# A change to a kernel

A Trainium2 kernel in Tile. Each change is traced through the code before it is run; then its result is given, and at the end why.

## The kernel

This version passes the check below. Parts that the changes do not touch are left out, as marked.

~~~python
import math
from contextlib import ExitStack
import concourse.bass as bass
import concourse.tile as tile
from concourse import mybir
# ... lines 6 to 11 stand in the diff
ALU = mybir.AluOpType
AX = mybir.AxisListType
PSUM = bass.MemoryType.PSUM
P = 128
PACK = 8
BITS = 4
MAXQ = 15
# ... lines 19 to 45 stand in the diff
    D = wo.shape[0]
    INTER = g_qw.shape[1]
    NTOK = B * S
    TB = 512
    NB = NTOK // TB
    TPB = TB // P
    KC = H // P
    FC = (INTER + P - 1) // P
    NCB = (INTER + CB - 1) // CB
    FPB = CB // P
    QT = S // P
    BPS = S // TB
# ... lines 58 to 74 stand in the diff
        w = min(CB, INTER - n * CB)
        for kc in range(KC):
# ... lines 77 to 83 stand in the diff
    bo_sb = const.tile([P, H], F32, tag="bo", name="bo_sb")
    bqk_sb = const.tile([P, 2], F32, tag="bqk", name="bqk_sb")
    bv_sb = const.tile([P, D], F32, tag="bv", name="bv_sb")
    def norm_t(blk):
        mv = small.tile([P, TPB, 2], F32, tag="mv", name=f"mv_{blk}")
        for i in range(TPB):
            st = small.tile([P, 6], F32, tag="st", name=f"st_{blk}_{i}")
            nc.vector.bn_stats(st, xt[blk * TPB + i])
            nc.vector.bn_aggr(mv[:, i, :], st)
        ve = small.tile([P, TPB], F32, tag="ve", name=f"ve_{blk}")
        nc.vector.tensor_scalar(ve, mv[:, :, 1], EPS, None, ALU.add)
        sd = small.tile([P, TPB], F32, tag="sd", name=f"sd_{blk}")
        nc.scalar.activation(sd, ve, AF.Sqrt)
        r0 = small.tile([P, TPB], F32, tag="r0", name=f"r0_{blk}")
        nc.vector.reciprocal(r0, sd)
        t = small.tile([P, TPB], F32, tag="t", name=f"t_{blk}")
        nc.vector.tensor_mul(t, r0, r0)
        nc.vector.tensor_mul(t, t, ve)
        nc.vector.tensor_scalar(t, t, -0.5, 1.5, ALU.mult, ALU.add)
        r = small.tile([P, TPB], F32, tag="r", name=f"r_{blk}")
        nc.vector.tensor_mul(r, r0, t)
        xnT = xnp.tile([P, KC, TB], F32, tag="xnT", name=f"xnT_{blk}")
        for i in range(TPB):
            xn = xnp.tile([P, H], F32, tag="xn", name=f"xn_{blk}_{i}")
            nc.vector.tensor_scalar(
                xn, xt[blk * TPB + i], mv[:, i, 0:1], r[:, i : i + 1], ALU.subtract, ALU.mult
            )
            pt = ps_tr.tile([P, KC, P], F32, tag="tr", name=f"pt_{blk}_{i}")
            for kc in range(KC):
                nc.tensor.transpose(pt[:, kc, :], xn[:, kc * P : (kc + 1) * P], ident)
            nc.vector.tensor_copy(xnT[:, :, i * P : (i + 1) * P], pt)
        return xnT
    def gate_up(blk, xnT, dq=None):
        for fc in range(FC):
            w = fw(fc)
            n, c = fc // FPB, (fc % FPB) * P
            gu = ps_mm.tile([P, 2 * TB], F32, tag="mm", name=f"gu_{blk}_{fc}")
            for half, wt in ((0, wg), (1, wu)):
                for kc in range(KC):
                    nc.tensor.matmul(
                        gu[:w, half * TB : (half + 1) * TB],
                        wt[kc, n][:, c : c + w],
                        xnT[:, kc, :],
                        start=(kc == 0),
                        stop=(kc == KC - 1),
                    )
                if dq is not None:
                    dq(fc, half)
            sg = xnp.tile([P, TB], F32, tag="sg", name=f"sg_{blk}_{fc}")
            nc.scalar.activation(sg[:w], gu[:w, 0:TB], AF.Silu)
            nc.vector.tensor_mul(hT[fc][:w], sg[:w], gu[:w, TB : 2 * TB])
    def down(blk, store):
        for i in range(TPB):
            t = blk * TPB + i
            po = ps_acc.tile([P, H], F32, tag="acc", name=f"po_{blk}_{i}")
            for fc in range(FC):
                w = fw(fc)
                nc.tensor.matmul(
                    po,
                    hT[fc][:w, i * P : (i + 1) * P],
                    wd[fc][:w],
                    start=(fc == 0),
                    stop=(fc == FC - 1),
                )
            nc.vector.scalar_tensor_tensor(xt[t], po, 0.5, xt[t], ALU.mult, ALU.add)
            if store:
                nc.sync.dma_start(of[t * P : (t + 1) * P, :], xt[t])
# ... lines 151 to 163 stand in the diff
            gno = prep.tile([NP, 1], I32, tag="gno", name="gno")
            gnf = prep.tile([NP, 1], F32, tag="gnf", name="gnf")
            ng = prep.tile([NP, 1], F32, tag="ng", name="ng")
            ng1 = prep.tile([NP, 1], F32, tag="ng1", name="ng1")
            nc.vector.memset(idx, 0)
            nc.vector.memset(qz, 0)
            nc.gpsimd.memset(s_all, 0.0)
            nc.gpsimd.memset(gno, -1)
            nc.gpsimd.memset(ng, float(NG["g"]))
            nc.gpsimd.memset(ng[64:NP], float(NG["d"]))
            for p0, sc, zz, ix in GW.values():
                G, K = sc.shape[0], ix.shape[0]
                nc.sync.dma_start(idx[p0 : p0 + G, :K], ix.partition_broadcast(G))
                nc.sync.dma_start(qz[p0 : p0 + G, : zz.shape[1]], zz)
                nc.sync.dma_start(s_all[p0 : p0 + G, : sc.shape[1]], sc)
                nc.gpsimd.iota(gno[p0 : p0 + G], pattern=[[0, 1]], base=0, channel_multiplier=1)
            nc.vector.tensor_copy(gnf, gno)
            nc.vector.tensor_scalar(ng1, ng, -1.0, None, ALU.add)
            nc.gpsimd.iota(sh, pattern=[[0, 1]], base=0, channel_multiplier=1)
            nc.vector.tensor_scalar(sh, sh, PACK - 1, 2, ALU.bitwise_and, ALU.logical_shift_left)
            nc.vector.tensor_scalar(neg, idx, 0.0, ng, ALU.is_lt, ALU.mult)
            nc.vector.tensor_tensor(oh, idx, neg, ALU.add)
            nc.vector.tensor_scalar(oh, oh, 0.0, ng1, ALU.max, ALU.min)
            nc.vector.tensor_scalar(oh, oh, gnf, None, ALU.is_equal)
            nc.vector.tensor_copy(ohb, oh)
            zi = idx.rearrange("g (c j) -> g c j", j=PACK)
            for j in range(PACK):
                nc.vector.tensor_scalar(
# ... lines 192 to 199 stand in the diff
            qw = qws[which]
            ncol = qw.shape[1]
# ... lines 202 to 215 stand in the diff
            ps = ps_tr.tile([P, CB], F32, tag="tr", name=f"ps_{nm}")
            pz = ps_acc.tile([P, CB], F32, tag="acc", name=f"pz_{nm}")
            krow = slice(kc * P, kc * P + rows)
            nc.tensor.matmul(
                pz[:rows, :w], ohb[p0 : p0 + G, krow], z_all[p0 : p0 + G, c0 : c0 + w], start=True, stop=True
            )
# ... lines 222 to 228 stand in the diff
            return [
                lambda which=which, kc=kc, wt=wt: dequant(which, kc, n * CB, wt[kc, n])
                for which, wt in (("g", wg), ("u", wu))
                for kc in range(KC)
            ]
# ... lines 234 to 241 stand in the diff
            for j, work in enumerate(todo):
                slot = (n - 1) * FPB * 2 + j * FPB * 2 // len(todo)
                slots.setdefault(slot, []).append(work)
        for fc in range(FC):
            slots.setdefault(2 * fc + 1, []).append(lambda fc=fc: dequant("d", fc, 0, wd[fc]))
        def dq_slot(fc, half):
            for work in slots.get(2 * fc + half, []):
                work()
        gate_up(0, xnT, dq_slot)
        nc.sync.dma_start(wqkv_sb, wqkv.rearrange("(kc p) f -> p kc f", p=P))
        nc.sync.dma_start(wo_sb, wo)
        nc.sync.dma_start(bo_sb, bo.partition_broadcast(P))
        nc.sync.dma_start(bv_sb, bqkv[2 * D : 3 * D].partition_broadcast(P))
        nc.sync.dma_start(bqk_sb, bqkv[0 : 2 * D].rearrange("(t p) -> p t", p=P))
    att_x = {}
    for blk in range(NB):
        if blk:
            gate_up(blk, xnT)
        if blk + 1 < NB:
            xnT = norm_t(blk + 1)
        else:
# ... lines 263 to 269 stand in the diff
            for j in range(BPS):
                xa = att_x[b0 + j]
                for nm, col, dst in (("q", 0, qT), ("k", 1, kT)):
                    pq = ps_acc.tile([P, TB], F32, tag="acc", name=f"p{nm}_{b}_{j}")
                    for kc in range(KC):
                        nc.tensor.matmul(
                            pq,
                            wqkv_sb[:, kc, col * D : (col + 1) * D],
                            xa[:, kc, :],
                            start=(kc == 0),
                            stop=(kc == KC - 1),
                        )
                    tt = att.tile([P, TB], F32, tag=f"{nm}{j}", name=f"{nm}T_{b}_{j}")
                    nc.vector.tensor_scalar(tt, pq, bqk_sb[:, col : col + 1], None, ALU.add)
                    dst.append(tt)
                pv = ps_acc.tile([P, TPB, D], F32, tag="acc", name=f"pv_{b}_{j}")
                for i in range(TPB):
                    for kc in range(KC):
                        nc.tensor.matmul(
                            pv[:, i, :],
                            xa[:, kc, i * P : (i + 1) * P],
                            wqkv_sb[:, kc, 2 * D : 3 * D],
                            start=(kc == 0),
                            stop=(kc == KC - 1),
# ... lines 294 to 298 left out
            def scores(i):
                sc = ps_mm.tile([P, S], F32, tag="mm", name=f"sc_{b}_{i}")
# ... lines 301 to 305 left out
                mx = small.tile([P, 1], F32, tag="mx", name=f"mx_{b}_{i}")
                nc.vector.tensor_reduce(mx, sc, AX.X, ALU.max)
                nmx = small.tile([P, 1], F32, tag="nmx", name=f"nmx_{b}_{i}")
                nc.vector.tensor_scalar(nmx, mx, -ISD, None, ALU.mult)
                pr = attp.tile([P, S], F32, tag="pr", name=f"pr_{b}_{i}")
                sm = small.tile([P, 1], F32, tag="sm", name=f"sm_{b}_{i}")
                nc.scalar.activation(pr, sc, AF.Exp, bias=nmx, scale=ISD, accum_out=sm)
                rs = small.tile([P, 1], F32, tag="rs", name=f"rs_{b}_{i}", bufs=QT)
                nc.vector.reciprocal(rs, sm)
                xi = xt[b * QT + i]
                nc.gpsimd.tensor_tensor(xi, xi, bo_sb, ALU.add)
                return pr, rs
            def probs_t(i, pr):
                c = (i % TPB) * P
                for g in range(QT // 4):
                    pt = ps_tr.tile([P, 4, P], F32, tag="tr", name=f"ppt_{b}_{i}_{g}")
                    for kk in range(4):
                        kt = 4 * g + kk
# ... lines 324 to 328 left out
            def attend(j, rss):
                po = ps_acc.tile([P, TB], F32, tag="acc", name=f"pav_{b}_{j}")
                for kt in range(QT):
                    nc.tensor.matmul(
# ... lines 333 to 336 left out
                        stop=(kt == QT - 1),
                    )
                oT = attp.tile([P, TB], F32, tag="oT", name=f"oT_{b}_{j}")
                nc.vector.tensor_copy(oT, po)
                for i in range(TPB):
                    t = b * QT + j * TPB + i
                    pw = ps_acc.tile([P, H], F32, tag="acc", name=f"pw_{b}_{j}_{i}")
                    nc.tensor.matmul(pw, oT[:, i * P : (i + 1) * P], wo_sb, start=True, stop=True)
                    nc.vector.scalar_tensor_tensor(xt[t], pw, rss[i], xt[t], ALU.mult, ALU.add)
            state = {}
            for i in range(QT + 1):
                if i < QT:
                    state[i] = scores(i)
                if i == 2:
                    if b + 1 < B:
                        for j in range(BPS):
                            att_x[b0 + BPS + j] = norm_t(b0 + BPS + j)
                    else:
                        xnT = norm_t(0)
                if i > 0:
                    probs_t(i - 1, state[i - 1][0])
                    if i % TPB == 0:
                        attend(i // TPB - 1, [state[m][1] for m in range(i - TPB, i)])
    for blk in range(NB):
        gate_up(blk, xnT)
# ... lines 362 to 367 stand in the diff
    "L0_ffn_up_qweight", "L0_ffn_up_scales", "L0_ffn_up_qzeros", "L0_ffn_up_g_idx",
    "L0_ffn_down_qweight", "L0_ffn_down_scales", "L0_ffn_down_qzeros", "L0_ffn_down_g_idx",
]
_OUTS = [((2, 1024, 512), "float32")]
def kernel(**inputs):
    import numpy as _np
    import concourse.bacc as _bacc
    import concourse.tile as _tile
    from concourse import mybir as _mybir
    from concourse.bass_utils import run_bass_kernel_spmd as _run
    nc = _bacc.Bacc("TRN2", target_bir_lowering=False, num_devices=1)
    arrays, args = {}, []
    for name in _INS:
        a = _np.ascontiguousarray(inputs[name])
        arrays[f"in_{name}_dram"] = a
        args.append(nc.dram_tensor(f"in_{name}_dram", a.shape, _mybir.dt.from_np(a.dtype), kind="ExternalInput").ap())
    for i, (shape, dtype) in enumerate(_OUTS):
        dt = _mybir.dt.from_np(_np.dtype(dtype))
        args.append(nc.dram_tensor(f"out_{i}_dram", shape, dt, kind="ExternalOutput").ap())
    with _tile.TileContext(nc) as tc:
        macaron_block(tc, *args)
# ... lines 389 to 391 left out
~~~

## The check

Each version is built for the chip and then run in the instruction-level simulator with its race detector on. The run must end, and the outputs must be finite and agree with the reference within bounds. A version can fail by a data race, a semaphore race, a deadlock, NaN or inf, wrong values, a read of memory that it has not written, or a refusal by the build. The simulator fills memory that was never written with NaN and refuses most reads of bytes that still belong to an earlier tile. Tile gives a tile its slot at its first write; tiles of one tag take their slots in the order in which the code first writes them, while other ready work may be reordered; a deadlock over slots is found when the kernel is built. The race detector takes semaphore waits and drains, with what follows from them, as order. Queue order serves between TensorE's matmuls and transposes, except in the row-tile case below; on another engine it does not order a compute instruction's write after an earlier compute instruction's read, whatever the distance. It also counts as data races, when nothing orders them, two engines on one PSUM bank and 32-partition quadrant, reads included; two matmuls from different row tiles of one tiling mode into one bank and quadrant; and two Pool instructions in which different Q7 cores both read or both write the same 16 partitions, the cores being counted from each operand's start partition. A wait on an engine's compute instruction covers its earlier compute instructions. Most reads of SBUF or PSUM bytes last written under another tensor's name are refused, padding included.

## Change 1, to the kernel above

~~~diff
--- before.py
+++ after.py
@@ -6,6 +6,7 @@
 from concourse.masks import make_identity
 from concourse._compat import with_exitstack
 F32 = mybir.dt.float32
+F16 = mybir.dt.float16
 BF16 = mybir.dt.bfloat16
 I32 = mybir.dt.int32
 AF = mybir.ActivationFunctionType
@@ -19,27 +20,9 @@
 EPS = 1e-5
 CB = 512
 @with_exitstack
-def macaron_block(
-    ctx: ExitStack,
-    tc: tile.TileContext,
-    x: bass.AP,
-    wqkv: bass.AP,
-    bqkv: bass.AP,
-    wo: bass.AP,
-    bo: bass.AP,
-    g_qw: bass.AP,
-    g_sc: bass.AP,
-    g_qz: bass.AP,
-    g_idx: bass.AP,
-    u_qw: bass.AP,
-    u_sc: bass.AP,
-    u_qz: bass.AP,
-    u_idx: bass.AP,
-    d_qw: bass.AP,
-    d_sc: bass.AP,
-    d_qz: bass.AP,
-    d_idx: bass.AP,
-    out: bass.AP,
+def general_block(
+    ctx: ExitStack, tc, x, wqkv, bqkv, wo, bo, g_qw, g_sc, g_qz, g_idx, u_qw, u_sc, u_qz, u_idx,
+    d_qw, d_sc, d_qz, d_idx, out, xt, ident,
 ):
     nc = tc.nc
     B, S, H = x.shape
@@ -58,17 +41,13 @@
     ISD = 1.0 / math.sqrt(D)
     def fw(fc):
         return min(P, INTER - fc * P)
-    xf = x.flatten_outer_dims()
     of = out.flatten_outer_dims()
-    const = ctx.enter_context(tc.tile_pool(name="const", bufs=1))
-    xnp = ctx.enter_context(tc.tile_pool(name="xnp", bufs=2))
-    small = ctx.enter_context(tc.tile_pool(name="small", bufs=4))
-    ps_mm = ctx.enter_context(tc.tile_pool(name="ps_mm", bufs=2, space=PSUM))
-    ps_acc = ctx.enter_context(tc.tile_pool(name="ps_acc", bufs=2, space=PSUM))
-    ps_tr = ctx.enter_context(tc.tile_pool(name="ps_tr", bufs=2, space=PSUM))
-    ident = const.tile([P, P], F32, tag="ident", name="ident")
-    make_identity(nc, ident)
-    xt = [const.tile([P, H], F32, tag=f"x{i}", name=f"x{i}") for i in range(NTOK // P)]
+    const = ctx.enter_context(tc.tile_pool(name="g_const", bufs=1))
+    xnp = ctx.enter_context(tc.tile_pool(name="g_xnp", bufs=2))
+    small = ctx.enter_context(tc.tile_pool(name="g_small", bufs=4))
+    ps_mm = ctx.enter_context(tc.tile_pool(name="g_ps_mm", bufs=2, space=PSUM))
+    ps_acc = ctx.enter_context(tc.tile_pool(name="g_ps_acc", bufs=2, space=PSUM))
+    ps_tr = ctx.enter_context(tc.tile_pool(name="g_ps_tr", bufs=2, space=PSUM))
     wg = {}
     wu = {}
     for n in range(NCB):
@@ -77,7 +56,9 @@
             wg[kc, n] = const.tile([P, w], F32, tag=f"wg{kc}_{n}", name=f"wg{kc}_{n}")
             wu[kc, n] = const.tile([P, w], F32, tag=f"wu{kc}_{n}", name=f"wu{kc}_{n}")
     wd = [const.tile([P, H], F32, tag=f"wd{fc}", name=f"wd{fc}") for fc in range(FC)]
-    hG = [const.tile([P, 4, TB], F32, tag=f"hG{g}", name=f"hG{g}") for g in range((FC + 3) // 4)]
+    hG = [
+        const.tile([P, min(4, FC - 4 * g), TB], F32, tag=f"hG{g}", name=f"hG{g}") for g in range((FC + 3) // 4)
+    ]
     hT = [hG[fc // 4][:, fc % 4, :] for fc in range(FC)]
     wqkv_sb = const.tile([P, KC, 3 * D], F32, tag="wqkv", name="wqkv_sb")
     wo_sb = const.tile([P, H], F32, tag="wo", name="wo_sb")
@@ -151,13 +132,13 @@
     GW = {"g": (0, g_sc, g_qz, g_idx), "u": (32, u_sc, u_qz, u_idx), "d": (64, d_sc, d_qz, d_idx)}
     NG = {k: v[1].shape[0] for k, v in GW.items()}
     NP = 64 + NG["d"]
-    with tc.tile_pool(name="dqc", bufs=1) as dqc, tc.tile_pool(name="dqp", bufs=2) as dqp:
+    with tc.tile_pool(name="g_dqc", bufs=1) as dqc, tc.tile_pool(name="g_dqp", bufs=2) as dqp:
         s_all = dqc.tile([NP, INTER], F32, tag="s_all", name="s_all")
         z_all = dqc.tile([NP, INTER], BF16, tag="z_all", name="z_all")
         oh = dqc.tile([NP, INTER], F32, tag="oh", name="oh")
         ohb = dqc.tile([NP, INTER], BF16, tag="ohb", name="ohb")
         sh = dqc.tile([P, 1], I32, tag="sh", name="sh")
-        with tc.tile_pool(name="prep", bufs=1) as prep:
+        with tc.tile_pool(name="g_prep", bufs=1) as prep:
             qz = prep.tile([NP, INTER // PACK], I32, tag="qz", name="qz")
             idx = prep.tile([NP, INTER], I32, tag="idx", name="idx")
             neg = prep.tile([NP, INTER], F32, tag="neg", name="neg")
@@ -192,8 +173,6 @@
                     zi[:, :, j], qz, BITS * j, MAXQ, ALU.logical_shift_right, ALU.bitwise_and
                 )
             nc.vector.tensor_scalar(z_all, idx, 1.0, None, ALU.add)
-        for i in range(TPB):
-            nc.sync.dma_start(xt[i], xf[i * P : (i + 1) * P, :])
         qws = {"g": g_qw, "u": u_qw, "d": d_qw}
         def dequant(which, kc, c0, dest):
             p0, G = GW[which][0], NG[which]
@@ -202,14 +181,14 @@
             rows = min(P, qw.shape[0] * PACK - kc * P)
             w = dest.shape[1]
             nm = f"{which}_{kc}_{c0}"
-            raw = dqp.tile([P, CB], I32, tag="raw", name=f"raw_{nm}", bufs=4)
+            raw = dqp.tile([P, CB], I32, tag="raw", name=f"raw_{nm}", bufs=2)
             src = bass.AP(
                 tensor=qw.tensor,
                 offset=qw.offset + kc * (P // PACK) * ncol + c0,
                 ap=[[ncol, rows // PACK], [0, PACK], [1, w]],
             )
             nc.sync.dma_start(raw[:rows, :w], src)
-            q = dqp.tile([P, CB], I32, tag="q", name=f"q_{nm}")
+            q = dqp.tile([P, CB], I32, tag="q", name=f"q_{nm}", bufs=1)
             nc.vector.tensor_scalar(
                 q[:rows, :w], raw[:rows, :w], sh[:rows], MAXQ, ALU.logical_shift_right, ALU.bitwise_and
             )
@@ -222,7 +201,7 @@
             nc.tensor.matmul(
                 ps[:rows, :w], oh[p0 : p0 + G, krow], s_all[p0 : p0 + G, c0 : c0 + w], start=True, stop=True
             )
-            qd = dqp.tile([P, CB], F32, tag="qd", name=f"qd_{nm}")
+            qd = dqp.tile([P, CB], F32, tag="qd", name=f"qd_{nm}", bufs=1)
             nc.vector.tensor_tensor(qd[:rows, :w], q[:rows, :w], pz[:rows, :w], ALU.subtract)
             nc.vector.tensor_tensor(dest[:rows], qd[:rows, :w], ps[:rows, :w], ALU.mult)
         def col_block(n):
@@ -234,8 +213,6 @@
         for work in col_block(0):
             work()
         xnT = norm_t(0)
-        for i in range(TPB, NTOK // P):
-            nc.sync.dma_start(xt[i], xf[i * P : (i + 1) * P, :])
         slots = {}
         for n in range(1, NCB):
             todo = col_block(n)
@@ -263,7 +240,7 @@
             for j in range(BPS):
                 att_x[j] = norm_t(j)
         down(blk, False)
-    with tc.tile_pool(name="att", bufs=1) as att, tc.tile_pool(name="attp", bufs=2) as attp:
+    with tc.tile_pool(name="g_att", bufs=1) as att, tc.tile_pool(name="g_attp", bufs=2) as attp:
         for b in range(B):
             b0 = b * BPS
             qT, kT, v = [], [], []
@@ -362,6 +339,534 @@
         if blk + 1 < NB:
             xnT = norm_t(blk + 1)
         down(blk, True)
+SMIN, SMAX = 2.0**-14, 2.0**-6
+XS = 2.0**10
+HS = 2.0
+QS = 2.0**4
+WS = 2.0**10
+OS = 2.0**-24
+LNP = 14 * math.log(2.0)
+class Fast:
+    def __init__(self, tc, ins, out):
+        self.tc, self.nc = tc, tc.nc
+        (self.x, self.wqkv, self.bqkv, self.wo, self.bo, self.g_qw, self.g_sc, self.g_qz, self.g_idx,
+         self.u_qw, self.u_sc, self.u_qz, self.u_idx, self.d_qw, self.d_sc, self.d_qz, self.d_idx) = ins
+        self.out = out
+        self.B, self.S, self.H = self.x.shape
+        self.D = self.wo.shape[0]
+        self.INTER = self.g_qw.shape[1]
+        self.NTOK = self.B * self.S
+        self.KC = self.H // P
+        self.FC = (self.INTER + P - 1) // P
+        self.GD = self.d_sc.shape[0]
+        self.NU = self.NTOK // 512
+        self.blocks = [(0, 256), (256, 512), (768, 512), (1280, self.INTER - 1280)]
+        self.n_act = 0
+    def fw(self, fc):
+        return min(P, self.INTER - fc * P)
+    def before(self, const, ctx):
+        nc, tc = self.nc, self.tc
+        KC, FC, H, INTER, GD = self.KC, self.FC, self.H, self.INTER, self.GD
+        FCP = FC * P
+        xf = self.x.flatten_outer_dims()
+        pre = ctx.enter_context(tc.tile_pool(name="pre", bufs=1))
+        pps = ctx.enter_context(tc.tile_pool(name="pre_ps", bufs=1, space=PSUM))
+        ga = pre.tile([P, 2, KC], I32, name="ga")
+        gd = pre.tile([32, INTER // 32], I32, name="gd")
+        sc = pre.tile([P, 3, INTER * KC // P], F32, name="sc")
+        nc.sync.dma_start(ga[:, 0, :], self.g_idx.rearrange("(p j) -> p j", p=P))
+        nc.sync.dma_start(ga[:, 1, :], self.u_idx.rearrange("(p j) -> p j", p=P))
+        nc.sync.dma_start(gd, self.d_idx.rearrange("(p j) -> p j", p=32))
+        nsc = INTER * KC // P
+        nsd = GD * H // P
+        nc.scalar.dma_start(sc[:, 0, :], self.g_sc.rearrange("g c -> (g c)").rearrange("(p j) -> p j", p=P))
+        nc.scalar.dma_start(sc[:, 1, :], self.u_sc.rearrange("g c -> (g c)").rearrange("(p j) -> p j", p=P))
+        nc.vector.memset(sc[:, 2, :], SMAX)
+        nc.scalar.dma_start(
+            sc[:, 2, 0:nsd], self.d_sc.rearrange("g c -> (g c)").rearrange("(p j) -> p j", p=P)
+        )
+        NP = 64 + GD
+        self.gw = {"g": (0, KC), "u": (32, KC), "d": (64, GD)}
+        s_all = pre.tile([64, FCP], F32, name="s_all")
+        qz = pre.tile([NP, INTER // PACK], I32, name="qz")
+        nc.gpsimd.memset(qz, 0)
+        nc.gpsimd.memset(s_all[:, INTER:FCP], 1.0)
+        for k, s, z in (("g", self.g_sc, self.g_qz), ("u", self.u_sc, self.u_qz), ("d", self.d_sc, self.d_qz)):
+            p0, G = self.gw[k]
+            if k != "d":
+                nc.sync.dma_start(s_all[p0 : p0 + G, :INTER], s)
+            nc.scalar.dma_start(qz[p0 : p0 + G, : z.shape[1]], z)
+        self.xp = [const.tile([P, 2, H], F32, tag=f"x{i}", name=f"x{i}") for i in range(self.NTOK // P // 2)]
+        for i in range(self.NTOK // P):
+            eng = nc.sync if i % 2 == 0 else nc.scalar
+            eng.dma_start(self.xp[i // 2][:, i % 2, :], xf[i * P : (i + 1) * P, :])
+        self.xt = [self.xp[i // 2][:, i % 2, :] for i in range(self.NTOK // P)]
+        self.ident = const.tile([P, P], F32, tag="ident", name="ident")
+        make_identity(nc, self.ident)
+        ea = pre.tile([P, 2, KC], I32, name="ea")
+        ed = pre.tile([32, INTER // 32], I32, name="ed")
+        nc.gpsimd.iota(ea, pattern=[[0, 2], [1, KC]], base=0, channel_multiplier=KC)
+        nc.gpsimd.iota(ed, pattern=[[1, INTER // 32]], base=0, channel_multiplier=INTER // 32)
+        nc.vector.tensor_scalar(ea, ea, 7, None, ALU.logical_shift_right)
+        nc.vector.tensor_scalar(ed, ed, 7, None, ALU.logical_shift_right)
+        bad = pre.tile([P, 4], F32, name="bad")
+        nea = pre.tile([P, 2, KC], F32, name="nea")
+        ned = pre.tile([32, INTER // 32], F32, name="ned")
+        nc.vector.memset(bad, 0.0)
+        nc.vector.tensor_tensor(nea, ga, ea, ALU.not_equal)
+        nc.vector.tensor_tensor(ned, gd, ed, ALU.not_equal)
+        nc.vector.tensor_reduce(bad[:, 0:1], nea, AX.XY, ALU.max)
+        nc.vector.tensor_reduce(bad[:32, 1:2], ned, AX.X, ALU.max)
+        sq = pre.tile([P, 3 * nsc], F32, name="sq")
+        scf = sc.rearrange("p a j -> p (a j)")
+        nc.vector.tensor_tensor(sq, scf, scf, ALU.mult)
+        lim = pre.tile([P, 2], F32, name="lim")
+        nc.vector.tensor_reduce(lim[:, 0:1], sq, AX.X, ALU.min)
+        nc.vector.tensor_reduce(lim[:, 1:2], sq, AX.X, ALU.max)
+        nc.vector.tensor_scalar(bad[:, 2:3], lim[:, 0:1], SMIN * SMIN, None, ALU.is_lt)
+        nc.vector.tensor_scalar(bad[:, 3:4], lim[:, 1:2], SMAX * SMAX, None, ALU.is_gt)
+        b1 = pre.tile([P, 1], F32, name="b1")
+        nc.vector.tensor_reduce(b1, bad, AX.X, ALU.max)
+        ones = pre.tile([P, 1], F32, name="ones")
+        nc.gpsimd.memset(ones, 1.0)
+        pf = pps.tile([1, 1], F32, name="pf")
+        nc.tensor.matmul(pf, b1, ones, start=True, stop=True)
+        self.flag = const.tile([1, 1], I32, tag="flag", name="flag")
+        nc.vector.tensor_copy(self.flag, pf)
+        self.sh = const.tile([P, 1], I32, tag="sh", name="sh")
+        nc.gpsimd.iota(self.sh, pattern=[[0, 1]], base=0, channel_multiplier=1)
+        nc.vector.tensor_scalar(self.sh, self.sh, PACK - 1, 2, ALU.bitwise_and, ALU.logical_shift_left)
+        self.z_all = const.tile([NP, INTER], BF16, tag="z_all", name="z_all")
+        zi = pre.tile([NP, INTER // PACK, PACK], I32, name="zi")
+        for j in range(PACK):
+            nc.vector.tensor_scalar(zi[:, :, j], qz, BITS * j, MAXQ, ALU.logical_shift_right, ALU.bitwise_and)
+        nc.vector.tensor_scalar(self.z_all, zi.rearrange("g c j -> g (c j)"), 1.0, None, ALU.add)
+        self.sel = const.tile([NP, GD, P], BF16, tag="sel", name="sel")
+        for p0, G in self.gw.values():
+            nc.scalar.copy(
+                self.sel[p0 : p0 + G, 0:G, :],
+                self.ident[p0 : p0 + G, p0 : p0 + G].unsqueeze(2).to_broadcast([G, G, P]),
+            )
+        pst = pps.tile([P, 2, FC, KC], F32, name="pst")
+        for h, p0 in ((0, 0), (1, 32)):
+            for fc in range(FC):
+                nc.tensor.transpose(
+                    pst[:, h, fc, :],
+                    s_all[p0 : p0 + KC, fc * P : (fc + 1) * P],
+                    self.ident[p0 : p0 + KC, p0 : p0 + KC],
+                )
+        sT = pre.tile([P, 2, FC, KC], F32, name="sT")
+        nc.vector.tensor_copy(sT, pst)
+        self.rho = const.tile([P, 2, FC, KC - 1], F32, tag="rho", name="rho")
+        nc.vector.reciprocal(self.rho, sT[:, :, :, 1:KC])
+        nc.vector.tensor_tensor(self.rho, self.rho, sT[:, :, :, 0 : KC - 1], ALU.mult)
+        self.sF = const.tile([P, 2, FC], F32, tag="sF", name="sF")
+        nc.vector.tensor_scalar(self.sF[:, 0, :], sT[:, 0, :, KC - 1], 1.0 / XS, None, ALU.mult)
+        nc.vector.tensor_scalar(self.sF[:, 1, :], sT[:, 1, :, KC - 1], HS / XS, None, ALU.mult)
+    def norm_t(self, u, tag, xT):
+        nc = self.nc
+        mv = self.small.tile([P, 4, 2], F32, tag="mv", name=f"mv_{tag}")
+        for i in range(4):
+            st = self.small.tile([P, 6], F32, tag="st", name=f"st_{tag}_{i}")
+            nc.vector.bn_stats(st, self.xt[4 * u + i])
+            nc.vector.bn_aggr(mv[:, i, :], st)
+        ve = self.small.tile([P, 4], F32, tag="ve", name=f"ve_{tag}")
+        nc.vector.tensor_scalar(ve, mv[:, :, 1], EPS, None, ALU.add)
+        y = self.small.tile([P, 4], F32, tag="y", name=f"y_{tag}")
+        yi = self.small.tile([P, 4], I32, tag="yi", name=f"yi_{tag}")
+        t = self.small.tile([P, 4], F32, tag="t", name=f"t_{tag}")
+        nc.vector.tensor_scalar(yi, ve.bitcast(I32), 1, None, ALU.logical_shift_right)
+        nc.vector.tensor_scalar(y.bitcast(I32), yi, -1.0, float(0x5F3759DF), ALU.mult, ALU.add)
+        for n in range(3):
+            nc.vector.tensor_tensor(t, y, y, ALU.mult)
+            nc.vector.tensor_tensor(t, t, ve, ALU.mult)
+            nc.vector.tensor_scalar(t, t, -0.5, 1.5, ALU.mult, ALU.add)
+            nc.vector.scalar_tensor_tensor(y, y, XS if n == 2 else 1.0, t, ALU.mult, ALU.mult)
+        for i in range(4):
+            xn = self.ln.tile([P, self.H], F32, tag="xn", name=f"xn_{tag}_{i}")
+            nc.vector.tensor_scalar(
+                xn, self.xt[4 * u + i], mv[:, i, 0:1], y[:, i : i + 1], ALU.subtract, ALU.mult
+            )
+            hl = self.ln.tile([P, 2, self.H], F16, tag="hl", name=f"hl_{tag}_{i}")
+            nc.scalar.copy(hl[:, 0, :], xn)
+            nc.gpsimd.tensor_tensor(hl[:, 1, :], xn, hl[:, 0, :], ALU.subtract)
+            nc.sync.dma_start(
+                xT[:, :, i * P : (i + 1) * P], hl.rearrange("p a c -> p (a c)"), transpose=True
+            )
+    def dequant(self, which, kc, c0, w, dest, pool, psum):
+        nc = self.nc
+        p0, G = self.gw[which]
+        qw = {"g": self.g_qw, "u": self.u_qw, "d": self.d_qw}[which]
+        ncol = qw.shape[1]
+        rows = min(P, qw.shape[0] * PACK - kc * P)
+        nm = f"{which}_{kc}_{c0}"
+        raw = pool.tile([P, CB], I32, tag="raw", name=f"raw_{nm}", bufs=4)
+        src = bass.AP(
+            tensor=qw.tensor,
+            offset=qw.offset + kc * (P // PACK) * ncol + c0,
+            ap=[[ncol, rows // PACK], [0, PACK], [1, w]],
+        )
+        nc.sync.dma_start(raw[:rows, :w], src)
+        q = pool.tile([P, CB], I32, tag="q", name=f"q_{nm}", bufs=2)
+        nc.vector.tensor_scalar(
+            q[:rows, :w], raw[:rows, :w], self.sh[:rows], MAXQ, ALU.logical_shift_right, ALU.bitwise_and
+        )
+        pz = psum.tile([P, 2, CB], F32, tag="d", name=f"pz_{nm}")
+        nc.tensor.matmul(
+            pz[:rows, 0, :w],
+            self.sel[p0 : p0 + G, min(kc, G - 1), :rows],
+            self.z_all[p0 : p0 + G, c0 : c0 + w],
+            start=True,
+            stop=True,
+        )
+        nc.vector.tensor_tensor(dest[:rows], q[:rows, :w], pz[:rows, 0, :w], ALU.subtract)
+    def after(self, ctx):
+        nc, tc = self.nc, self.tc
+        KC, FC, H, INTER, GD, D = self.KC, self.FC, self.H, self.INTER, self.GD, self.D
+        base = ctx.enter_context(tc.tile_pool(name="base", bufs=1))
+        self.small = ctx.enter_context(tc.tile_pool(name="small", bufs=2))
+        self.ln = ctx.enter_context(tc.tile_pool(name="ln", bufs=3))
+        self.wk = ctx.enter_context(tc.tile_pool(name="wk", bufs=3))
+        self.ps = ctx.enter_context(tc.tile_pool(name="ps", bufs=2, space=PSUM))
+        dram = ctx.enter_context(tc.tile_pool(name="dram", bufs=1, space=bass.MemoryType.DRAM))
+        self.xTp = ctx.enter_context(tc.tile_pool(name="xTp", bufs=4))
+        NU = self.NU
+        def new_xT(nm):
+            return self.xTp.tile([P, 2 * KC, 512], F16, tag="xT", name=f"xT_{nm}")
+        with tc.tile_pool(name="rdp", bufs=1) as rdp:
+            sa = rdp.tile([GD - 1, H], F32, name="sa")
+            sb = rdp.tile([GD - 1, H], F32, name="sb")
+            nc.scalar.dma_start(sa, self.d_sc[0 : GD - 1, :])
+            nc.scalar.dma_start(sb, self.d_sc[1:GD, :])
+            nc.vector.reciprocal(sb, sb)
+            nc.vector.tensor_tensor(sa, sa, sb, ALU.mult)
+            rd_d = dram.tile([GD - 1, H], F32, name="rd_d")
+            nc.scalar.dma_start(rd_d, sa)
+        self.rd = base.tile([P, GD - 1, H], F32, tag="rd", name="rd")
+        nc.scalar.dma_start(self.rd, rd_d.rearrange("g c -> (g c)").partition_broadcast(P))
+        self.sd9 = base.tile([P, H], F32, tag="sd9", name="sd9")
+        nc.scalar.dma_start(self.sd9, self.d_sc[GD - 1, :].partition_broadcast(P))
+        nc.vector.tensor_scalar(self.sd9, self.sd9, 0.5 / HS, None, ALU.mult)
+        self.iw = {}
+        for n, (c0, w) in enumerate(self.blocks):
+            for k in "gu":
+                for kc in range(KC):
+                    self.iw[k, kc, n] = base.tile([P, w], F16, tag=f"iw{k}{kc}_{n}", name=f"iw{k}{kc}_{n}")
+        self.iwd = [base.tile([P, H], F16, tag=f"iwd{fc}", name=f"iwd{fc}") for fc in range(FC)]
+        with tc.tile_pool(name="dq", bufs=1) as dq, tc.tile_pool(name="ff1", bufs=1) as ff:
+            self.ff = ff
+            def dq_block(n):
+                c0, w = self.blocks[n]
+                return [
+                    lambda k=k, kc=kc: self.dequant(k, kc, c0, w, self.iw[k, kc, n], dq, self.ps)
+                    for k in "gu"
+                    for kc in range(KC)
+                ]
+            xT = {}
+            xT[0] = new_xT("f0")
+            self.norm_t(0, "f0", xT[0])
+            for wk in dq_block(0):
+                wk()
+            todo = []
+            for n in range(1, len(self.blocks)):
+                todo.append(dq_block(n))
+            dd = [lambda fc=fc: self.dequant("d", fc, 0, H, self.iwd[fc], dq, self.ps) for fc in range(FC)]
+            def extra(fc):
+                if fc == 0:
+                    for wk in todo[0]:
+                        wk()
+                    dd[0]()
+                if fc == 3:
+                    for wk in todo[1]:
+                        wk()
+                if fc == 7:
+                    for wk in todo[2]:
+                        wk()
+                if fc + 1 < FC:
+                    dd[fc + 1]()
+            for u in range(NU):
+                self.ffn(u, xT[u], "a", extra if u == 0 else None)
+                if u == 0:
+                    self.weights(base)
+                if u + 1 < NU and u + 1 not in xT:
+                    xT[u + 1] = new_xT(f"f{u + 1}")
+                    self.norm_t(u + 1, f"f{u + 1}", xT[u + 1])
+        with tc.tile_pool(name="att", bufs=2) as att:
+            self.att = att
+            for b in range(self.B):
+                xa = []
+                for j in range(2):
+                    t = new_xT(f"a{b}{j}")
+                    self.norm_t(2 * b + j, f"a{b}{j}", t)
+                    xa.append(t)
+                self.attention(b, xa)
+        with tc.tile_pool(name="ff2", bufs=1) as ff:
+            self.ff = ff
+            for u in range(NU):
+                t = new_xT(f"s{u}")
+                self.norm_t(u, f"s{u}", t)
+                self.ffn(u, t, "b", None)
+    def ffn(self, u, xT, ph, extra):
+        nc = self.nc
+        KC, FC, H, GD = self.KC, self.FC, self.H, self.GD
+        pd = []
+        for p in range(2):
+            pd.append(self.ps.tile([P, 2, H], F32, tag="d", name=f"pd_{ph}{u}_{p}"))
+        for fc in range(FC):
+            w = self.fw(fc)
+            n = next(i for i, (c0, cw) in enumerate(self.blocks) if c0 <= fc * P < c0 + cw)
+            c = fc * P - self.blocks[n][0]
+            nm = f"{ph}{u}_{fc}"
+            gu = self.ps.tile([P, 2, 512], F32, tag="gu", name=f"gu_{nm}")
+            for kc in range(KC):
+                for h, k in ((0, "g"), (1, "u")):
+                    for part in range(2):
+                        nc.tensor.matmul(
+                            gu[:w, h, :],
+                            self.iw[k, kc, n][:, c : c + w],
+                            xT[:, part * KC + kc, :],
+                            start=(kc == 0 and part == 0),
+                            stop=(part == 1),
+                            skip_group_check=True,
+                        )
+                    if kc < KC - 1:
+                        r = self.rho[:w, h, fc, kc : kc + 1]
+                        if h == 0 or kc == 0:
+                            nc.scalar.mul(gu[:w, h, :], gu[:w, h, :], r)
+                        else:
+                            nc.vector.tensor_scalar(gu[:w, h, :], gu[:w, h, :], r, None, ALU.mult)
+            sg = self.ff.tile([P, 512], F32, tag="sg", name=f"sg_{nm}", bufs=2)
+            nc.scalar.activation(sg[:w], gu[:w, 0, :], AF.Silu, scale=self.sF[:w, 0, fc : fc + 1])
+            hf = self.ff.tile([P, 512], F32, tag="hf", name=f"hf_{nm}", bufs=2)
+            nc.vector.scalar_tensor_tensor(
+                hf[:w], gu[:w, 1, :], self.sF[:w, 1, fc : fc + 1], sg[:w], ALU.mult, ALU.mult
+            )
+            hh = self.ff.tile([P, 2, 512], F16, tag="hh", name=f"hh_{nm}", bufs=4)
+            nc.scalar.copy(hh[:w, 0, :], hf[:w])
+            nc.gpsimd.tensor_tensor(hh[:w, 1, :], hf[:w], hh[:w, 0, :], ALU.subtract)
+            for p in range(2):
+                for t in range(2):
+                    for part in range(2):
+                        nc.tensor.matmul(
+                            pd[p][:, t, :],
+                            hh[:w, part, (2 * p + t) * P : (2 * p + t + 1) * P],
+                            self.iwd[fc][:w],
+                            start=(fc == 0 and part == 0),
+                            stop=(part == 1),
+                            skip_group_check=True,
+                        )
+                if fc < GD - 1:
+                    nc.vector.tensor_tensor(
+                        pd[p], pd[p], self.rd[:, fc, :].unsqueeze(1).to_broadcast([P, 2, H]), ALU.mult
+                    )
+            if extra is not None:
+                extra(fc)
+        of = self.out.flatten_outer_dims()
+        for p in range(2):
+            y = self.wk.tile([P, 2, H], F32, tag="f4", name=f"y_{ph}{u}_{p}")
+            nc.vector.tensor_tensor(y, pd[p], self.sd9.unsqueeze(1).to_broadcast([P, 2, H]), ALU.mult)
+            xp = self.xp[2 * u + p]
+            nc.gpsimd.tensor_tensor(xp, xp, y, ALU.add)
+            if ph == "b":
+                r0 = (4 * u + 2 * p) * P
+                nc.sync.dma_start(of[r0 : r0 + 2 * P, :].rearrange("(t p) c -> p t c", p=P), xp)
+    def weights(self, base):
+        nc, tc = self.nc, self.tc
+        KC, H, D = self.KC, self.H, self.D
+        self.wq = base.tile([P, 2, KC, 3 * D], F16, tag="wq", name="wq")
+        self.woh = base.tile([P, 2, H], F16, tag="woh", name="woh")
+        self.bo_sb = base.tile([P, H], F32, tag="bo", name="bo_sb")
+        self.bqk = base.tile([P, 2], F32, tag="bqk", name="bqk")
+        self.bv = base.tile([P, D], F32, tag="bv", name="bv")
+        self.scl = base.tile([P, 1], F32, tag="scl", name="scl")
+        self.gam = base.tile([P, 1], F32, tag="gam", name="gam")
+        nc.sync.dma_start(self.bo_sb, self.bo.partition_broadcast(P))
+        nc.sync.dma_start(self.bv, self.bqkv[2 * D : 3 * D].partition_broadcast(P))
+        nc.sync.dma_start(self.bqk, self.bqkv[0 : 2 * D].rearrange("(t p) -> p t", p=P))
+        with tc.tile_pool(name="wp", bufs=1) as wp:
+            w32 = wp.tile([P, KC, 3 * D], F32, name="w32")
+            wo32 = wp.tile([P, H], F32, name="wo32")
+            nc.sync.dma_start(w32, self.wqkv.rearrange("(kc p) f -> p kc f", p=P))
+            nc.sync.dma_start(wo32, self.wo)
+            b3 = wp.tile([P, 3], F32, name="b3")
+            nc.sync.dma_start(b3, self.bqkv.rearrange("(t p) -> p t", p=P))
+            wf = w32.rearrange("p k f -> p (k f)")
+            mm = wp.tile([P, 6], F32, name="mm")
+            nc.vector.tensor_reduce(mm[:, 0:1], wf, AX.X, ALU.max)
+            nc.vector.tensor_reduce(mm[:, 1:2], wf, AX.X, ALU.min)
+            nc.vector.tensor_reduce(mm[:, 2:3], b3, AX.X, ALU.max)
+            nc.vector.tensor_reduce(mm[:, 3:4], b3, AX.X, ALU.min)
+            nc.vector.tensor_scalar(mm[:, 2:4], mm[:, 2:4], 1.0 / 512, None, ALU.mult)
+            nc.vector.tensor_reduce(mm[:, 4:5], wo32, AX.X, ALU.max)
+            nc.vector.tensor_reduce(mm[:, 5:6], wo32, AX.X, ALU.min)
+            mn = wp.tile([P, 6], F32, name="mn")
+            nc.vector.tensor_scalar(mn, mm, -1.0, None, ALU.mult)
+            nc.vector.tensor_tensor(mm, mm, mn, ALU.max)
+            m2 = wp.tile([P, 2], F32, name="m2")
+            nc.vector.tensor_reduce(m2[:, 0:1], mm[:, 0:4], AX.X, ALU.max)
+            nc.vector.tensor_reduce(m2[:, 1:2], mm[:, 4:6], AX.X, ALU.max)
+            pm = self.ps.tile([P, 2, 512], F32, tag="d", name="pm")
+            nc.tensor.transpose(pm[:2, 0, 0:P], m2, self.ident)
+            m1 = wp.tile([2, 1], F32, name="m1")
+            nc.vector.tensor_reduce(m1, pm[:2, 0, 0:P], AX.X, ALU.max)
+            nc.vector.tensor_scalar(m1, m1, 2.0**-40, 2.0**40, ALU.max, ALU.min)
+            pw = wp.tile([2, 2], F32, name="pw")
+            nc.vector.tensor_scalar(
+                pw[:, 0:1].bitcast(I32), m1.bitcast(I32), 0x7F800000, None, ALU.bitwise_and
+            )
+            nc.vector.tensor_scalar(
+                pw[:, 1:2].bitcast(I32), pw[:, 0:1].bitcast(I32), -1.0, float(0x7F000000), ALU.mult, ALU.add
+            )
+            dg = wp.tile([2, 2, 2], F32, name="dg")
+            for j in range(2):
+                nc.vector.tensor_scalar(dg[:, j, :], self.ident[:2, :2], pw[:, j : j + 1], None, ALU.mult)
+            on2 = wp.tile([2, P], F32, name="on2")
+            nc.vector.memset(on2, 1.0)
+            nc.tensor.matmul(pm[:, 1, 0:4], on2, dg.rearrange("p a b -> p (a b)"), start=True, stop=True)
+            ms = wp.tile([P, 4], F32, name="ms")
+            nc.vector.tensor_copy(ms, pm[:, 1, 0:4])
+            inv = wp.tile([P, 2], F32, name="inv")
+            nc.vector.tensor_scalar(inv, ms[:, 2:4], WS, None, ALU.mult)
+            wqf = self.wq.rearrange("p a k f -> p a (k f)")
+            nc.scalar.mul(wqf[:, 0, :], wf, inv[:, 0:1])
+            nc.vector.scalar_tensor_tensor(
+                wqf[:, 1, :], wf, inv[:, 0:1], wqf[:, 0, :], ALU.mult, ALU.subtract
+            )
+            nc.scalar.mul(self.woh[:, 0, :], wo32, inv[:, 1:2])
+            nc.vector.scalar_tensor_tensor(
+                self.woh[:, 1, :], wo32, inv[:, 1:2], self.woh[:, 0, :], ALU.mult, ALU.subtract
+            )
+            nc.vector.tensor_scalar(self.bqk, self.bqk, ms[:, 2:3], QS, ALU.mult, ALU.mult)
+            nc.vector.tensor_scalar(self.bv, self.bv, ms[:, 2:3], QS, ALU.mult, ALU.mult)
+            nc.vector.tensor_tensor(self.scl, ms[:, 0:1], ms[:, 0:1], ALU.mult)
+            nc.vector.tensor_scalar(self.scl, self.scl, 1.0 / math.sqrt(D) / QS / QS, None, ALU.mult)
+            nc.vector.tensor_tensor(self.gam, ms[:, 0:1], ms[:, 1:2], ALU.mult)
+            nc.vector.tensor_scalar(self.gam, self.gam, 1.0 / (QS * OS * WS), None, ALU.mult)
+    PARTS = ((0, 0), (0, 1), (1, 0))
+    def attention(self, b, xa):
+        nc = self.nc
+        KC, H, D, S = self.KC, self.H, self.D, self.S
+        QT = S // P
+        sq = QS / (XS * WS)
+        qk = self.xTp.tile([P, 2, 2, S], F16, tag="xT", name=f"qk_{b}")
+        vv = self.xTp.tile([P, 2, QT, D], F16, tag="xT", name=f"vv_{b}")
+        for c in range(2):
+            pq = self.ps.tile([P, 2, 512], F32, tag="d", name=f"pq_{b}_{c}")
+            for kc in range(KC):
+                for a, m in self.PARTS:
+                    for h in range(2):
+                        nc.tensor.matmul(
+                            pq[:, h, :],
+                            self.wq[:, a, kc, c * D : (c + 1) * D],
+                            xa[h][:, m * KC + kc, :],
+                            start=(kc == 0 and a == 0 and m == 0),
+                            stop=(kc == KC - 1 and a == 1),
+                            skip_group_check=True,
+                        )
+            t = self.wk.tile([P, S], F32, tag="f4", name=f"tq_{b}_{c}")
+            nc.vector.tensor_scalar(
+                t, pq.rearrange("p h t -> p (h t)"), sq, self.bqk[:, c : c + 1], ALU.mult, ALU.add
+            )
+            nc.scalar.copy(qk[:, c, 0, :], t)
+            nc.gpsimd.tensor_tensor(qk[:, c, 1, :], t, qk[:, c, 0, :], ALU.subtract)
+        pv = self.ps.tile([P, QT, D], F32, tag="d", name=f"pv_{b}")
+        for i in range(QT):
+            for kc in range(KC):
+                for a, m in self.PARTS:
+                    nc.tensor.matmul(
+                        pv[:, i, :],
+                        xa[i // 4][:, a * KC + kc, (i % 4) * P : (i % 4 + 1) * P],
+                        self.wq[:, m, kc, 2 * D : 3 * D],
+                        start=(kc == 0 and a == 0 and m == 0),
+                        stop=(kc == KC - 1 and a == 1),
+                    )
+        t = self.wk.tile([P, QT, D], F32, tag="f4", name=f"tv_{b}")
+        nc.vector.scalar_tensor_tensor(
+            t, pv, sq, self.bv.unsqueeze(1).to_broadcast([P, QT, D]), ALU.mult, ALU.add
+        )
+        nc.scalar.copy(vv[:, 0], t)
+        nc.gpsimd.tensor_tensor(vv[:, 1], t, vv[:, 0], ALU.subtract)
+        rss = {}
+        pT = {}
+        for i in range(QT):
+            j, c = i // 4, (i % 4) * P
+            if c == 0:
+                pT[j] = self.att.tile([P, 2 * QT, 512], F16, tag="pT", name=f"pT_{b}_{j}")
+            sc = self.ps.tile([P, 2, 512], F32, tag="gu", name=f"sc_{b}_{i}")
+            for a, m in self.PARTS:
+                for h in range(2):
+                    nc.tensor.matmul(
+                        sc[:, h, :],
+                        qk[:, 0, a, i * P : (i + 1) * P],
+                        qk[:, 1, m, h * 512 : (h + 1) * 512],
+                        start=(a == 0 and m == 0),
+                        stop=(a == 1),
+                        skip_group_check=True,
+                    )
+            scf = sc.rearrange("p h t -> p (h t)")
+            mx = self.small.tile([P, 1], F32, tag="mx", name=f"mx_{b}_{i}")
+            nc.vector.tensor_reduce(mx, scf, AX.X, ALU.max)
+            nmx = self.small.tile([P, 1], F32, tag="nmx", name=f"nmx_{b}_{i}")
+            nc.vector.tensor_scalar(nmx, mx, self.scl, -1.0, ALU.mult, ALU.mult)
+            nc.vector.tensor_scalar(nmx, nmx, LNP, None, ALU.add)
+            pr = self.wk.tile([P, S], F32, tag="f4", name=f"pr_{b}_{i}")
+            sm = self.small.tile([P, 1], F32, tag="sm", name=f"sm_{b}_{i}")
+            nc.scalar.activation(pr, scf, AF.Exp, bias=nmx, scale=self.scl, accum_out=sm)
+            rs = self.small.tile([P, 1], F32, tag="rs", name=f"rs_{b}_{i}", bufs=QT)
+            nc.vector.reciprocal(rs, sm)
+            nc.vector.tensor_scalar(rs, rs, self.gam, None, ALU.mult)
+            rss[i] = rs
+            ph = self.att.tile([P, 2, S], F16, tag="ph", name=f"ph_{b}_{i}", bufs=3)
+            nc.scalar.copy(ph[:, 0, :], pr)
+            nc.gpsimd.tensor_tensor(ph[:, 1, :], pr, ph[:, 0, :], ALU.subtract)
+            nc.sync.dma_start(pT[j][:, :, c : c + P], ph.rearrange("p a s -> p (a s)"), transpose=True)
+            xi = self.xt[b * QT + i]
+            nc.gpsimd.tensor_tensor(xi, xi, self.bo_sb, ALU.add)
+        for j in range(2):
+            po = self.ps.tile([P, 2, 512], F32, tag="d", name=f"po_{b}_{j}")
+            for kt in range(QT):
+                for a, m in self.PARTS:
+                    nc.tensor.matmul(
+                        po[:, 0, :],
+                        vv[:, a, kt, :],
+                        pT[j][:, m * QT + kt, :],
+                        start=(kt == 0 and a == 0 and m == 0),
+                        stop=(kt == QT - 1 and a == 1),
+                        skip_group_check=True,
+                    )
+            oh = self.att.tile([P, 2, 512], F16, tag="oh", name=f"oh_{b}_{j}")
+            nc.scalar.activation(oh[:, 0, :], po[:, 0, :], AF.Copy, scale=OS)
+            nc.vector.scalar_tensor_tensor(
+                oh[:, 1, :], po[:, 0, :], OS, oh[:, 0, :], ALU.mult, ALU.subtract
+            )
+            for p in range(2):
+                pw = self.ps.tile([P, 2, 512], F32, tag="d", name=f"pw_{b}_{j}_{p}")
+                for t in range(2):
+                    i = 2 * p + t
+                    for a, m in self.PARTS:
+                        nc.tensor.matmul(
+                            pw[:, t, :],
+                            oh[:, a, i * P : (i + 1) * P],
+                            self.woh[:, m, :],
+                            start=(a == 0 and m == 0),
+                            stop=(a == 1),
+                            skip_group_check=True,
+                        )
+                    xi = self.xt[b * QT + 4 * j + i]
+                    nc.vector.scalar_tensor_tensor(xi, pw[:, t, :], rss[4 * j + i], xi, ALU.mult, ALU.add)
+def macaron_block(tc, *args):
+    nc = tc.nc
+    ins, out = args[:-1], args[-1]
+    with tc.tile_pool(name="const", bufs=1) as const:
+        fast = Fast(tc, ins, out)
+        with ExitStack() as ctx:
+            fast.before(const, ctx)
+        bad = nc.values_load(fast.flag, min_val=0, max_val=P)
+        with tc.If(bad == 0) as cmp:
+            with ExitStack() as ctx:
+                fast.after(ctx)
+        with cmp.Else():
+            general_block(tc, *args, fast.xt, fast.ident)
 _INS = [
     "L0_attn_x", "L0_attn_Wqkv", "L0_attn_bqkv", "L0_attn_Wo", "L0_attn_bo",
     "L0_ffn_gate_qweight", "L0_ffn_gate_scales", "L0_ffn_gate_qzeros", "L0_ffn_gate_g_idx",
~~~

### Trace

1. Hunks, in order.
- F16 is added.
- `general_block` replaces the old entry. It takes `xt` and `ident` from its caller, and its pools gain the prefix `g_`.
- The last `hG` tile shrinks to `min(4, FC - 4 * g)` chunks.
- The dequant buffers go to `raw` 2, `q` 1 and `qd` 1. The x loads leave `general_block`.
- New class `Fast`: `before` holds input checks, zeros, selectors, scale ratios and x loads. `norm_t` uses a bit-trick rsqrt, an f16 split and a DMA transpose. `dequant` uses PSUM tag `d`. `after`, `ffn`, `weights` and `attention` use PSUM tags `d` and `gu`.
- New `macaron_block` loads a flag and picks `fast.after` or `general_block`.

2. Sizes. The output gives B=2, S=1024, H=512, so KC=4, NTOK=2048 and NU=4. INTER is not printed. The blocks require INTER > 1280, and `gd` requires a multiple of 32. Taking 1376 gives FC=11. For `sc[:, 2, 0:nsd]` to stay inside nsc = 1376*4/128 = 43, GD must be at most 10. The name `sd9` and the clamp `min(kc, G - 1)` agree with GD=10, so nsd=40 and NP=74. The trace below does not depend on the exact INTER, only on FC being at least 11.

3. `general_block` inputs: does it still get x and the identity? `before` loads every `self.xp` half with `eng.dma_start(self.xp[i // 2][:, i % 2, :], ...)`, and `make_identity(nc, self.ident)` fills the identity. Both live in `const`, which outlasts the branch. This closes. The third `hG` is 3 chunks wide, and `hT` reaches index 10 % 4 = 2, which fits. Whether the left-out lines 324 to 336 index `hG` cannot be seen.

4. `before`, its reads. `sel` is filled at partitions 0:4, 32:36 and 64:74, with columns 0:G. `dequant` reads `sel[p0 : p0 + G, min(kc, G - 1), :rows]`, inside those. `qz` is zeroed over 74 rows and then loaded, so `z_all` is defined. `s_all` has rows 0:4 and 32:36 loaded, its tail columns are memset to 1.0, and the transposes read only those rows. `bad` is memset before its partial writes. `pf` is one float in one bank; `pst` is 2*11*4*4 = 352 bytes, also one bank. The flag lies between 0 and 128, which is the range stated to `values_load`. This is sound.

5. PSUM space in `after`. `self.ps` has `bufs=2`. Tag `d` is `[P, 2, 512]` F32 = 4096 bytes = 2 banks, times 2 slots = 4 banks. Tag `gu` takes the other 4. The total is exactly 8, so no tag can hold a third tile.

6. SBUF in the attention phase, in bytes, at INTER=1376 and small tiles rounded to 32.
- const: 32768+512+32+32+2752+2560+288+96 = 39040.
- base: rd 18432, sd9 2048, iw 22016, iwd 11264, wq 6144, woh 2048, bo 2048, bv 512, three small 96 = 64608.
- small 832, ln 12288, wk 12288, xTp 32768.
- att: pT 32768, ph 12288, oh 4096 = 49152.
- Sum: 210976, against about 208 KiB. It fits with about 1,850 bytes left.

7. `norm_t(0)` and `dq_block(0)`. Eight dequants each take a `d` tile: the matmul writes `pz[:rows, 0, :w]` and the `tensor_tensor` subtract reads it, after which it is released. The first eight pass through two slots without trouble. The GpSimd subtraction reads `xn` and `hl`, both in SBUF, so it is legal.

8. `ffn(0, xT[0], "a", extra)`, first trip. `pd.append(self.ps.tile([P, 2, H], F32, tag="d", ...))` makes two tiles. At fc=0 the gate and up matmuls read `iw[k, kc, 0]`, written in step 7. Then, for p=0 and p=1, the matmul writes `pd[p][:, t, :]` from `self.iwd[fc][:w]`. These are the first writes of both tiles, so pd_a0_0 and pd_a0_1 take both slots of tag `d`.

9. Who writes `iwd[0]` before that matmul? Its only writer is `dd[0]()`, which is called in `extra(fc)` under `if fc == 0`. The call `extra(fc)` stands after the `for p in range(2)` loop that has already read `iwd[0]`. In code order the fc=0 down matmuls therefore read a tile that nothing has written. For fc=1, `dd[1]()` from `extra(0)` does come before. This is one fault, present on every trip through the fast branch.

10. Where do the dequants in `extra(0)` get their PSUM? `extra(0)` runs the eight works of `todo[0]`, then `dd[0]` and `dd[1]`. Each does `pz = psum.tile([P, 2, CB], F32, tag="d", ...)` with `psum` being `self.ps`. The first write of `pz_g_0_256` needs a `d` slot. Both are held by pd_a0_0 and pd_a0_1.

11. When are those two released? Their last accesses are `nc.vector.tensor_tensor(y, pd[p], self.sd9...)`, after fc=10. Between stand the accumulating matmuls of fc=1 to 10. The fc=1 down matmul reads `iwd[1]`, whose writer `dd[1]` subtracts a `pz` of tag `d`. The fc=2 gate matmul reads `iw[k, kc, 1]` (c0 = 256 = 2*128), which `todo[0]` writes, again through `pz`. So the cycle is: `pz_g_0_256` waits for the release of pd_a0_0; that release waits for the fc=1 and fc=2 matmuls; those wait for dequants behind `pz_g_0_256`.

12. Can reordering break the cycle? Tiles of one tag are first written in code order, so no `pz` of `extra(0)` can go ahead of pd_a0_0 and pd_a0_1. The `gu` tag has its own slots and cannot lend one. The branch taken at run time does not matter, since both bodies are built.

13. Remaining places. `pm` in `weights` is tag `d`, but it comes after `ffn(0)` has finished with `pd`. Later ffn calls pass no `extra`, or None for u > 0. In attention, `pq`, `pv`, `po` and `pw` are each consumed before a third is needed. The ACT and DVE rescales of `gu` rely on has_written bits left set by the earlier matmul. The Trainium skill, on the PSUM page, says engine writes do not alter those bits, so the next matmul without the first flag adds onto the scaled value. All DMA transposes are issued from `nc.sync`, one stream.

14. Weighing. Two faults stand. The slot cycle on tag `d` is certain on every schedule and is met while the kernel is built, before any simulated read. The unwritten read of `iwd[0]` would otherwise be met in simulation, unless the builder objects to it while tracing. The forecast is a deadlock over PSUM slots found at build, with the unwritten read as the alternative.

Verdict before the run: it deadlocks (chance of passing: 3 in 100).

### Result

The version deadlocked.

~~~text
DeadlockException: Deadlock detected!
Tile q_g_2_256_464 (needed by I-465, InstTensorScalarPtr from kernel.py::511) is waiting for a slot of tag 'q' of pool 'dq' (bufs=2); all of that tag's slots are held by q_g_0_256_450, q_g_1_256_457.
Tile raw_u_2_256_490 (needed by I-491, InstDMACopy from kernel.py::509) is waiting for a slot of tag 'raw' of pool 'dq' (bufs=4); all of that tag's slots are held by raw_g_2_256_462, raw_g_3_256_469, raw_u_0_256_476, raw_u_1_256_483.
Tile pz_g_0_256_452 (needed by I-453, InstMatmult from kernel.py::515) is waiting for a slot of tag 'd' of pool 'ps' (bufs=2); all of that tag's slots are held by pd_a0_0_406, pd_a0_1_407.
If the tiles on a line above must be live at the same time, raise bufs= for their tag or give some of them another tag.
  line 892, in kernel: with _tile.TileContext(nc) as tc:
~~~

## Trying a fix

Steps 10 and 11 found it: `pz_g_0_256_452` at I-453 needs tag `d`, held by `pd_a0_0_406` and `pd_a0_1_407`; waits on `q` and `raw` follow. Step 9's unwritten `iwd[0]` is mended too, as is `pst`, one bank written from row tiles 0 and 32 unordered.

~~~diff
--- before.py
+++ after.py
@@ -448,14 +448,15 @@
                 self.ident[p0 : p0 + G, p0 : p0 + G].unsqueeze(2).to_broadcast([G, G, P]),
             )
-        pst = pps.tile([P, 2, FC, KC], F32, name="pst")
+        pst = [pps.tile([P, FC, KC], F32, tag=f"pst{h}", name=f"pst{h}") for h in range(2)]
         for h, p0 in ((0, 0), (1, 32)):
             for fc in range(FC):
                 nc.tensor.transpose(
-                    pst[:, h, fc, :],
+                    pst[h][:, fc, :],
                     s_all[p0 : p0 + KC, fc * P : (fc + 1) * P],
                     self.ident[p0 : p0 + KC, p0 : p0 + KC],
                 )
         sT = pre.tile([P, 2, FC, KC], F32, name="sT")
-        nc.vector.tensor_copy(sT, pst)
+        for h in range(2):
+            nc.vector.tensor_copy(sT[:, h], pst[h])
         self.rho = const.tile([P, 2, FC, KC - 1], F32, tag="rho", name="rho")
         nc.vector.reciprocal(self.rho, sT[:, :, :, 1:KC])
@@ -512,5 +513,5 @@
             q[:rows, :w], raw[:rows, :w], self.sh[:rows], MAXQ, ALU.logical_shift_right, ALU.bitwise_and
         )
-        pz = psum.tile([P, 2, CB], F32, tag="d", name=f"pz_{nm}")
+        pz = psum.tile([P, 2, CB], F32, tag="gu", name=f"pz_{nm}")
         nc.tensor.matmul(
             pz[:rows, 0, :w],
@@ -572,9 +573,9 @@
                 todo.append(dq_block(n))
             dd = [lambda fc=fc: self.dequant("d", fc, 0, H, self.iwd[fc], dq, self.ps) for fc in range(FC)]
+            dd[0]()
             def extra(fc):
                 if fc == 0:
                     for wk in todo[0]:
                         wk()
-                    dd[0]()
                 if fc == 3:
                     for wk in todo[1]:
~~~

Each `gu` tile is last read by the Silu and the product before `extra(fc)`, so a `pz` of the same 4096 bytes finds a slot while `pd` keeps both `d` slots. `iwd[0]` is now written before `ffn` reads it. PSUM stays at 8 banks in `after`; `before` uses 3. The risk lies in the rest of the branch, never yet run: the bit-trick root, scaling inside PSUM, the float16 splits, SBUF with about 1,850 bytes spare, and the left-out lines of `general_block`. Chance of passing: 66 in 100.

The patched version passed the check.

The run confirms that the build now ends and the check passes; the patched version was not run on a chip. The patch cures the slot cycle for the check and keeps the change's design. It gives up separate slots: `pz` now shares the two `gu` slots with the gate and up tiles. The `dd[0]()` and `pst` hunks were tested by no run alone, and the result does not say which branch ran.

## Why change 1 failed

The deciding rule is slot order within one tag, given in the check: work inserted among an accumulator's matmuls must not need a slot that the accumulator holds when later ones of those matmuls wait on that work. Before the change the dequants in `gate_up(0, xnT, dq_slot)` drew on `ps_tr` and `ps_acc`, the gate and up tile on `ps_mm`, and the `po` tiles of `down` were first written only after that loop.

Two further rules bear on the lines mended by reading. A tile must be written before its first read in code order, which `iwd[0]` was not. Queue order does not serve across row tiles of one tiling mode in one bank and quadrant, and Tile adds no wait between these two sets of transposes into one tile, so the two sets of transposes into `pst` need two banks, or a wait or an explicit drain between them.

On a chip. The build stops while the instructions are being ordered, so no program exists and nothing reaches a chip.

The trace in hindsight. Steps 8 to 12 decided it and reached the reported cycle, though they do not name the stalls on `q` and `raw` that follow from it.

Step 4 is false in "This is sound." The two sets of transposes into `pst` take inputs at partitions 0 to 3 and 32 to 35, which are different row tiles, and both write one bank over all 128 partitions. By the check that is a data race. The patched version gives each set its own tile. The fault was not shown by a run.

Step 9's unwritten `iwd[0]` is real by the code. The patched version calls `dd[0]()` before the loop over `u`. That fault was not shown by a run either.

Step 2 is false in "The trace below does not depend on the exact INTER": the sums of step 6, and with them the spare bytes, rest on its guess of INTER=1376.

To carry over. When work is interleaved into a loop that holds PSUM accumulators to its end, check that inserted work on whose result the accumulators wait does not need a slot of a tag whose slots they all hold. Where matmuls or transposes of one tiling mode read from different 32-partition starts, check that they do not write one PSUM bank and quadrant with nothing but queue order between them.
